# A change to a kernel

A Trainium2 kernel in raw Bass. Each change is traced through the code before it is run; then its result is given, and at the end why.

## The inputs

The reference program's inputs, by name, type and shape:

~~~text
x: float32 [64, 128, 256]
adj: float32 [128, 128]
L0_gnn_Wq: float32 [256, 256]
L0_gnn_Wk: float32 [256, 256]
L0_gnn_Wv: float32 [256, 256]
L1_gnn_w_qkv: float32 [256, 768]
L1_gnn_w_proj: float32 [256, 256]
L1_gnn_b_proj: float32 [256]
L1_gnn_ln_gamma: float32 [256]
L1_gnn_ln_beta: float32 [256]
~~~

## The kernel

This version passes the check below.

~~~python
import concourse.bass as bass
from concourse import mybir
from contextlib import ExitStack
def gnn_two_layer_kernel(nc, x, adj, wq0, wk0, wv0, w_qkv, w_proj, b_proj, gamma, beta, out):
    fp32 = mybir.dt.float32
    f32r = mybir.dt.float32r
    ALU = mybir.AluOpType
    ACT = mybir.ActivationFunctionType
    BATCH, N, D = x.shape
    H = 8
    HD = D // H
    S = 2
    C = D // 128
    R = 128 // HD
    J = S * C
    PAIRS = BATCH // S
    HALF = C * S * N // 2
    EPS = 1e-5
    SCALE = float(HD) ** -0.5
    MASKED = 1e30
    LOOP_FROM, LOOP_TO = 6, PAIRS - 2
    x_pairs = x.rearrange("(p s) n d -> p n s d", s=S)
    out_pairs = out.rearrange("(p s) n d -> p n s d", s=S)
    ctx = ExitStack()
    with ctx:
        def sb(name, shape, dt=fp32):
            return ctx.enter_context(nc.sbuf_tensor(name, shape, dt))
        def sem(name):
            return ctx.enter_context(nc.semaphore(name))
        wq0_sb = sb("wq0_sb", [128, C, D])
        wk0_sb = sb("wk0_sb", [128, C, D])
        wv0_sb = sb("wv0_sb", [128, C, D])
        wqkv_sb = sb("wqkv_sb", [128, C, 3 * D])
        wproj_sb = sb("wproj_sb", [128, C, D])
        adj_sb = sb("adj_sb", [N, N])
        bias_bc = sb("bias_bc", [128, D])
        bias2 = sb("bias2", [128, S, D])
        gamma_bc = sb("gamma_bc", [128, D])
        beta_bc = sb("beta_bc", [128, D])
        beta2 = sb("beta2", [128, S, D])
        ident = sb("ident", [128, 128])
        mask_sb = sb("mask_sb", [N, N])
        eps_c = sb("eps_c", [128, S])
        mhalf_c = sb("mhalf_c", [128, S])
        m_hi = sb("m_hi", [128, C, D], f32r)
        m_lo = sb("m_lo", [128, C, D], f32r)
        wu_hi = sb("wu_hi", [128, C, S, D + N], f32r)
        wu_lo = sb("wu_lo", [128, C, S, D + N], f32r)
        wqk_hi = sb("wqk_hi", [128, C, 2 * D], f32r)
        wqk_lo = sb("wqk_lo", [128, C, 2 * D], f32r)
        wv1_hi = sb("wv1_hi", [128, C, D], f32r)
        wv1_lo = sb("wv1_lo", [128, C, D], f32r)
        wp_hi = sb("wp_hi", [128, C, D], f32r)
        wp_lo = sb("wp_lo", [128, C, D], f32r)
        x_sb = [sb(f"x_sb{b}", [N, S, D]) for b in range(2)]
        xT_hi = sb("xT_hi", [128, C, S, N], f32r)
        xT_lo = sb("xT_lo", [128, C, S, N], f32r)
        v0_sb = sb("v0_sb", [N, S, D])
        relm = sb("relm", [N, S, N])
        sq_junk = sb("sq_junk", [N, S, N])
        ssq = sb("ssq", [N, S])
        rnorm = sb("rnorm", [N, S])
        y0 = sb("y0", [N, S, D])
        st0 = sb("st0", [N, S, 6])
        mv0 = sb("mv0", [N, S, 2])
        ve0 = sb("ve0", [N, S])
        rstd0 = sb("rstd0", [N, S])
        x1 = [sb(f"x1_{b}", [N, S, D]) for b in range(2)]
        x1b = [sb(f"x1b_{b}", [N, S, D]) for b in range(2)]
        x1T_hi = sb("x1T_hi", [128, C, S, N], f32r)
        x1T_lo = sb("x1T_lo", [128, C, S, N], f32r)
        qT = sb("qT", [128, C, S, N])
        kT = sb("kT", [128, C, S, N])
        v1 = [sb(f"v1_{b}", [N, S, D]) for b in range(2)]
        nmax = sb("nmax", [N, R, J])
        rsum = sb("rsum", [N, R, J])
        rinv = sb("rinv", [N, R, J])
        prob = [sb(f"prob{b}", [N, R, J, N]) for b in range(2)]
        pT = sb("pT", [N, R, J, N])
        oT_hi = sb("oT_hi", [128, S, C, N], f32r)
        oT_lo = sb("oT_lo", [128, S, C, N], f32r)
        o_sb = sb("o_sb", [N, S, D])
        ores = sb("ores", [N, S, D])
        og = sb("og", [N, S, D])
        y1 = sb("y1", [N, S, D])
        st1 = sb("st1", [N, S, 6])
        mv1 = sb("mv1", [N, S, 2])
        ve1 = sb("ve1", [N, S])
        rstd1 = sb("rstd1", [N, S])
        st2 = sb("st2", [N, S, 6])
        mv2 = sb("mv2", [N, S, 2])
        ve2 = sb("ve2", [N, S])
        rstd2 = sb("rstd2", [N, S])
        x2 = [sb(f"x2_{b}", [N, S, D]) for b in range(2)]
        score = [ctx.enter_context(nc.psum_tensor(f"score{r}", [128, J, N], fp32)) for r in range(R)]
        work = [ctx.enter_context(nc.psum_tensor(f"work{b}", [128, 512], fp32)) for b in range(4)]
        vr_bank, v1_bank, rt_bank = [work[0], work[1]], work[2], work[3]
        o0_bank, xT_bank, pT_bank = work[0], work[1], [work[2], work[3], work[1], work[0]]
        u_bank, ot_bank, x1T_bank, pr_bank = work[2], work[3], work[0], work[1]
        q_bank, k_bank = work[3], work[2]
        weights_loaded = sem("weights_loaded")
        ident_zeroed = sem("ident_zeroed")
        ident_ready = sem("ident_ready")
        pool_consts = sem("pool_consts")
        m_made = sem("m_made")
        wvT_made = sem("wvT_made")
        setup_step = sem("setup_step")
        setup_done = sem("setup_done")
        x_loaded = [sem(f"x_loaded{b}") for b in range(2)]
        x2_stored = [sem(f"x2_stored{b}") for b in range(2)]
        xT_made = sem("xT_made")
        u_made = sem("u_made")
        vr_made = [sem(f"vr_made{s}") for s in range(S)]
        rel_made = sem("rel_made")
        o0_made = sem("o0_made")
        x1T_made = sem("x1T_made")
        q_made = sem("q_made")
        k_made = sem("k_made")
        v1_made = sem("v1_made")
        scores_made = sem("scores_made")
        pT_made = [sem(f"pT_made{r}") for r in range(R)]
        oT_made = sem("oT_made")
        pr_made = sem("pr_made")
        xT_hi_done = sem("xT_hi_done")
        u_hi_done = sem("u_hi_done")
        v0_done = [sem(f"v0_done{s}") for s in range(S)]
        ssq_done = sem("ssq_done")
        x1T_hi_done = sem("x1T_hi_done")
        q_done = sem("q_done")
        k_done = sem("k_done")
        v1_done = sem("v1_done")
        exp_done = [sem(f"exp_done{r}") for r in range(R)]
        pT_done = [sem(f"pT_done{r}") for r in range(R)]
        oT_hi_done = sem("oT_hi_done")
        xT_lo_done = sem("xT_lo_done")
        u_lo_done = sem("u_lo_done")
        relm_done = [sem(f"relm_done{s}") for s in range(S)]
        y0_done = sem("y0_done")
        st0_done = sem("st0_done")
        mv0_done = sem("mv0_done")
        x1_done = sem("x1_done")
        x1T_lo_done = sem("x1T_lo_done")
        max_done = [sem(f"max_done{r}") for r in range(R)]
        rinv_done = [sem(f"rinv_done{r}") for r in range(R)]
        oT_lo_done = sem("oT_lo_done")
        o_done = sem("o_done")
        st1_done = sem("st1_done")
        mv1_done = sem("mv1_done")
        og_done = sem("og_done")
        y1_done = sem("y1_done")
        st2_done = sem("st2_done")
        mv2_done = sem("mv2_done")
        x2_done = sem("x2_done")
        rnorm_done = sem("rnorm_done")
        ve0_done = sem("ve0_done")
        rstd0_done = sem("rstd0_done")
        x1b_done = sem("x1b_done")
        prob_done = [sem(f"prob_done{r}") for r in range(R)]
        ores_done = sem("ores_done")
        ve1_done = sem("ve1_done")
        rstd1_done = sem("rstd1_done")
        ve2_done = sem("ve2_done")
        rstd2_done = sem("rstd2_done")
        def wait(eng, semaphore, count):
            if not (isinstance(count, int) and count <= 0):
                eng.wait_ge(semaphore, count)
        def counts(eng, t):
            kept = {}
            def count(c):
                if isinstance(t, int):
                    return min(t + c, PAIRS)
                if c not in kept:
                    kept[c] = eng.snap(t + c)
                return kept[c]
            return count
        def dma_count(eng, t, c, b):
            if isinstance(t, int):
                return 8 * (t + c - b) + 16
            return eng.snap(8 * t + (8 * (c - b) + 16))
        def run_steps(eng, step):
            for t in range(LOOP_FROM):
                step(t, t % 2)
            with eng.Fori(LOOP_FROM, LOOP_TO - 1, 2) as t:
                step(t, 0)
                step(t + 1, 1)
            for t in range(LOOP_TO, PAIRS + 3):
                step(t, t % 2)
        def present(t, c):
            return not isinstance(t, int) or 0 <= t + c < PAIRS
        block = ctx.enter_context(nc.Block())
        @block.sync
        def _(sp):
            for dst, src in ((adj_sb, adj),
                             (wq0_sb, wq0.rearrange("(c p) n -> p c n", p=128)),
                             (wk0_sb, wk0.rearrange("(c p) n -> p c n", p=128)),
                             (wv0_sb, wv0.rearrange("(c p) n -> p c n", p=128)),
                             (wqkv_sb, w_qkv.rearrange("(c p) n -> p c n", p=128)),
                             (wproj_sb, w_proj.rearrange("(c p) n -> p c n", p=128)),
                             (bias_bc, b_proj.rearrange("(a n) -> a n", a=1).to_broadcast([128, D])),
                             (gamma_bc, gamma.rearrange("(a n) -> a n", a=1).to_broadcast([128, D])),
                             (beta_bc, beta.rearrange("(a n) -> a n", a=1).to_broadcast([128, D]))):
                sp.dma_start(dst[:], src).then_inc(weights_loaded, 16)
            for b in range(2):
                sp.dma_start(x_sb[b][:], x_pairs[b]).then_inc(x_loaded[b], 16)
            def step(t, b):
                count = counts(sp, t)
                if present(t, 2):
                    wait(sp, y0_done, count(1))
                    sp.dma_start(x_sb[b][:], x_pairs[t + 2]).then_inc(x_loaded[b], 16)
                if present(t, -3):
                    wait(sp, x2_done, count(-2))
                    sp.dma_start(out_pairs[t - 3], x2[1 - b][:]).then_inc(x2_stored[1 - b], 16)
            run_steps(sp, step)
            for b in range(2):
                sp.wait_ge(x2_stored[b], 16 * PAIRS // 2)
        @block.gpsimd
        def _(pool):
            nc.gpsimd.memset(ident[:], 0.0).then_inc(ident_zeroed, 1)
            nc.gpsimd.memset(eps_c[:], EPS).then_inc(pool_consts, 1)
            nc.gpsimd.memset(mhalf_c[:], -0.5).then_inc(pool_consts, 1)
            pool.wait_ge(ident_zeroed, 1)
            nc.gpsimd.affine_select(out=ident[:], in_=ident[:], compare_op=ALU.not_equal, fill=1.0, base=0,
                                    pattern=[[-1, 128]], channel_multiplier=1).then_inc(ident_ready, 1)
            pool.wait_ge(pool_consts, 2)
            pool.wait_ge(setup_done, 1)
            def inv_sqrt(mv, ve, ve_done, rstd, rstd_done, mv_ready, value):
                wait(pool, mv_ready, value)
                nc.gpsimd.tensor_tensor(ve[:], mv[:, :, 1], eps_c[:], ALU.add).then_inc(ve_done, 1)
                wait(pool, ve_done, value)
                nc.gpsimd.tensor_tensor(rstd[:], ve[:], mhalf_c[:], ALU.pow).then_inc(rstd_done, 1)
            def step(t, b):
                count = counts(pool, t)
                A, B, CC = present(t, 0), present(t, -1), present(t, -2)
                def normalise(r, c):
                    p = prob[(1 - b) if c == 0 else b]
                    wait(pool, rinv_done[r], count(c))
                    nc.gpsimd.tensor_tensor(p[:, r], p[:, r], rinv[:, r].unsqueeze(2).to_broadcast([N, J, N]),
                                            ALU.mult).then_inc(prob_done[r], 1)
                if CC:
                    normalise(R - 1, -1)
                if A:
                    wait(pool, ssq_done, count(1))
                    nc.gpsimd.tensor_tensor(rnorm[:], ssq[:], mhalf_c[:], ALU.pow).then_inc(rnorm_done, 1)
                if present(t, -3):
                    inv_sqrt(mv2, ve2, ve2_done, rstd2, rstd2_done, mv2_done, count(-2))
                if A:
                    inv_sqrt(mv0, ve0, ve0_done, rstd0, rstd0_done, mv0_done, count(1))
                if B:
                    wait(pool, x1_done, count(0))
                    wait(pool, ores_done, count(-2))
                    nc.gpsimd.tensor_tensor(x1b[1 - b][:], x1[1 - b][:], beta2[:], ALU.add).then_inc(x1b_done, 1)
                if B:
                    normalise(0, 0)
                    normalise(1, 0)
                if CC:
                    wait(pool, o_done, count(-1))
                    nc.gpsimd.tensor_tensor(ores[:], o_sb[:], x1b[b][:], ALU.add).then_inc(ores_done, 1)
                    inv_sqrt(mv1, ve1, ve1_done, rstd1, rstd1_done, mv1_done, count(-1))
                if B:
                    normalise(2, 0)
            run_steps(pool, step)
        @block.scalar
        def _(act):
            act.wait_ge(setup_done, 1)
            def copy_xT(count):
                wait(act, xT_made, count(2))
                nc.scalar.copy(xT_hi[:].rearrange("p c s n -> p (c s n)"), xT_bank[:]).then_inc(xT_hi_done, 1)
            def copy_u(count):
                wait(act, u_made, count(2))
                nc.scalar.copy(wu_hi[:, :, :, D:D + N],
                               u_bank[:].rearrange("p (c s n) -> p c s n", c=C, s=S)).then_inc(u_hi_done, 1)
            def step(t, b):
                count = counts(act, t)
                A, B, CC, NEXT = present(t, 0), present(t, -1), present(t, -2), present(t, 1)
                def copy_v0(s):
                    wait(act, relm_done[s], count(1))
                    wait(act, o0_made, count(0))
                    nc.scalar.copy(v0_sb[:, s], vr_bank[s][:, 0:D]).then_inc(v0_done[s], 1)
                def copy_pT(r):
                    wait(act, pT_made[r], count(-1))
                    wait(act, oT_made, count(-2))
                    nc.scalar.copy(pT[:, r].rearrange("p j n -> p (j n)"), pT_bank[r][:]).then_inc(pT_done[r], 1)
                def exps(r):
                    wait(act, max_done[r], count(0))
                    wait(act, pT_made[r], count(-2))
                    for j in range(J):
                        last = nc.scalar.activation(prob[1 - b][:, r, j], score[r][:, j], ACT.Exp,
                                                    bias=nmax[:, r, j:j + 1], scale=-1.0,
                                                    accum_out=rsum[:, r, j:j + 1])
                    last.then_inc(exp_done[r], 1)
                if A:
                    copy_v0(0)
                    copy_v0(1)
                if B:
                    wait(act, v1_made, count(0))
                    wait(act, oT_made, count(-2))
                    nc.scalar.copy(v1[1 - b][:].rearrange("p s n -> p (s n)"), v1_bank[:]).then_inc(v1_done, 1)
                if A:
                    wait(act, rel_made, count(1))
                    for s in range(S):
                        last = nc.scalar.activation(sq_junk[:, s], rt_bank[:, s * N:(s + 1) * N], ACT.Square,
                                                    accum_out=ssq[:, s:s + 1])
                    last.then_inc(ssq_done, 1)
                if NEXT:
                    copy_xT(count)
                if CC:
                    for r in range(R):
                        copy_pT(r)
                if B:
                    exps(0)
                if CC:
                    wait(act, oT_made, count(-1))
                    wait(act, pr_made, count(-2))
                    nc.scalar.copy(oT_hi[:].rearrange("p s c n -> p (s c n)"), ot_bank[:]).then_inc(oT_hi_done, 1)
                if NEXT:
                    copy_u(count)
                if A:
                    wait(act, x1T_made, count(1))
                    nc.scalar.copy(x1T_hi[:].rearrange("p c s n -> p (c s n)"), x1T_bank[:]).then_inc(x1T_hi_done, 1)
                if B:
                    exps(1)
                    exps(2)
                if A:
                    wait(act, q_made, count(1))
                    nc.scalar.copy(qT[:].rearrange("p c s n -> p (c s n)"), q_bank[:]).then_inc(q_done, 1)
                if B:
                    exps(3)
                if A:
                    wait(act, k_made, count(1))
                    nc.scalar.copy(kT[:].rearrange("p c s n -> p (c s n)"), k_bank[:]).then_inc(k_done, 1)
            copy_xT(lambda c: 1)
            copy_u(lambda c: 1)
            run_steps(act, step)
        @block.vector
        def _(dve):
            steps = [0]
            def in_turn(instruction):
                steps[0] += 1
                instruction.then_inc(setup_step, 1)
                dve.wait_ge(setup_step, steps[0])
            def split(hi, lo, full):
                in_turn(nc.vector.tensor_copy(hi, full))
                in_turn(nc.vector.tensor_tensor(lo, full, hi.bitcast(fp32), ALU.subtract))
            dve.wait_ge(weights_loaded, 9 * 16)
            dve.wait_ge(ident_ready, 1)
            nc.vector.tensor_scalar(mask_sb[:], adj_sb[:], 0.0, MASKED, ALU.is_equal, ALU.mult)
            nc.vector.tensor_copy(bias2[:], bias_bc[:].unsqueeze(1).to_broadcast([128, S, D]))
            nc.vector.tensor_copy(beta2[:], beta_bc[:].unsqueeze(1).to_broadcast([128, S, D]))
            in_turn(nc.vector.tensor_scalar(wqkv_sb[:, :, 0:D], wqkv_sb[:, :, 0:D], -SCALE, None, ALU.mult))
            split(wqk_hi[:], wqk_lo[:], wqkv_sb[:, :, 0:2 * D])
            split(wv1_hi[:], wv1_lo[:], wqkv_sb[:, :, 2 * D:3 * D])
            split(wp_hi[:], wp_lo[:], wproj_sb[:])
            dve.wait_ge(m_made, 1)
            split(m_hi[:], m_lo[:], work[0][:].rearrange("p (c n) -> p c n", c=C))
            dve.wait_ge(wvT_made, 1)
            for s in range(S):
                split(wu_hi[:, :, s, 0:D], wu_lo[:, :, s, 0:D], work[1][:].rearrange("p (c n) -> p c n", c=C))
            nc.vector.memset(st0[:], 0.0).then_inc(setup_done, 1)
            def split_xT(value):
                wait(dve, xT_hi_done, value)
                nc.vector.tensor_tensor(xT_lo[:].rearrange("p c s n -> p (c s n)"), xT_bank[:],
                                        xT_hi[:].bitcast(fp32).rearrange("p c s n -> p (c s n)"),
                                        ALU.subtract).then_inc(xT_lo_done, 1)
            def split_u(value):
                wait(dve, u_hi_done, value)
                nc.vector.tensor_tensor(wu_lo[:, :, :, D:D + N],
                                        u_bank[:].rearrange("p (c s n) -> p c s n", c=C, s=S),
                                        wu_hi[:, :, :, D:D + N].bitcast(fp32), ALU.subtract).then_inc(u_lo_done, 1)
            split_xT(1)
            split_u(1)
            def step(t, b):
                count = counts(dve, t)
                def norm_stats(y, st, mv, st_done, mv_done, value):
                    for s in range(S):
                        last = nc.vector.bn_stats(st[:, s], y[:, s])
                    last.then_inc(st_done, 1)
                    dve.wait_ge(setup_done, 1)
                    wait(dve, st_done, value)
                    for s in range(S):
                        last = nc.vector.bn_aggr(mv[:, s], st[:, s])
                    last.then_inc(mv_done, 1)
                def maxes(r):
                    dve.wait_ge(setup_done, 1)
                    if r == 0:
                        wait(dve, scores_made, count(0))
                    for j in range(J):
                        last = nc.vector.tensor_tensor_reduce(out=score[r][:, j], in0=score[r][:, j], in1=mask_sb[:],
                                                              scale=1.0, scalar=3e38, op0=ALU.add, op1=ALU.min,
                                                              accum_out=nmax[:, r, j:j + 1])
                    last.then_inc(max_done[r], 1)
                def inverses(r, c):
                    wait(dve, exp_done[r], count(c))
                    wait(dve, prob_done[r], count(c - 1))
                    nc.vector.reciprocal(rinv[:, r], rsum[:, r]).then_inc(rinv_done[r], 1)
                def mask_rel(s):
                    wait(dve, vr_made[s], count(1))
                    nc.vector.tensor_tensor(relm[:, s], vr_bank[s][:, D:D + N], adj_sb[:],
                                            ALU.mult).then_inc(relm_done[s], 1)
                A, B, CC, NEXT = present(t, 0), present(t, -1), present(t, -2), present(t, 1)
                LAST = present(t, -3)
                if A:
                    mask_rel(0)
                    mask_rel(1)
                if CC:
                    inverses(R - 1, -1)
                if LAST:
                    wait(dve, og_done, count(-2))
                    wait(dve, rstd1_done, count(-2))
                    wait(dve, ores_done, count(-2))
                    for s in range(S):
                        last = nc.vector.scalar_tensor_tensor(y1[:, s], og[:, s], rstd1[:, s:s + 1], ores[:, s],
                                                              ALU.mult, ALU.add)
                    last.then_inc(y1_done, 1)
                    wait(dve, y1_done, count(-2))
                    norm_stats(y1, st2, mv2, st2_done, mv2_done, count(-2))
                if B:
                    maxes(0)
                if NEXT:
                    split_xT(count(2))
                if A:
                    wait(dve, o0_made, count(1))
                    wait(dve, rnorm_done, count(1))
                    for s in range(S):
                        last = nc.vector.scalar_tensor_tensor(y0[:, s], o0_bank[:, s * D:(s + 1) * D], rnorm[:, s:s + 1],
                                                              x_sb[b][:, s], ALU.mult, ALU.add)
                    last.then_inc(y0_done, 1)
                    wait(dve, y0_done, count(1))
                    norm_stats(y0, st0, mv0, st0_done, mv0_done, count(1))
                if B:
                    maxes(1)
                if A:
                    wait(dve, rstd0_done, count(1))
                    wait(dve, x1b_done, count(-1))
                    for s in range(S):
                        last = nc.vector.tensor_scalar(x1[b][:, s], y0[:, s], mv0[:, s, 0:1], rstd0[:, s:s + 1],
                                                       ALU.subtract, ALU.mult)
                    last.then_inc(x1_done, 1)
                if LAST:
                    wait(dve, rstd2_done, count(-2))
                    wait(dve, x2_stored[1 - b], dma_count(dve, t, -5, 1 - b))
                    for s in range(S):
                        last = nc.vector.tensor_scalar(x2[1 - b][:, s], y1[:, s], mv2[:, s, 0:1], rstd2[:, s:s + 1],
                                                       ALU.subtract, ALU.mult)
                    last.then_inc(x2_done, 1)
                if CC:
                    wait(dve, oT_hi_done, count(-1))
                    nc.vector.tensor_tensor(oT_lo[:].rearrange("p s c n -> p (s c n)"), ot_bank[:],
                                            oT_hi[:].bitcast(fp32).rearrange("p s c n -> p (s c n)"),
                                            ALU.subtract).then_inc(oT_lo_done, 1)
                if B:
                    inverses(0, 0)
                    maxes(2)
                if A:
                    wait(dve, x1T_hi_done, count(1))
                    nc.vector.tensor_tensor(x1T_lo[:].rearrange("p c s n -> p (c s n)"), x1T_bank[:],
                                            x1T_hi[:].bitcast(fp32).rearrange("p c s n -> p (c s n)"),
                                            ALU.subtract).then_inc(x1T_lo_done, 1)
                if NEXT:
                    split_u(count(2))
                if B:
                    maxes(3)
                    inverses(1, 0)
                if CC:
                    wait(dve, pr_made, count(-1))
                    wait(dve, ores_done, count(-2))
                    nc.vector.tensor_tensor(o_sb[:].rearrange("p s n -> p (s n)"), pr_bank[:],
                                            bias2[:].rearrange("p s n -> p (s n)"), ALU.add).then_inc(o_done, 1)
                    wait(dve, o_done, count(-1))
                    norm_stats(o_sb, st1, mv1, st1_done, mv1_done, count(-1))
                    wait(dve, mv1_done, count(-1))
                    for s in range(S):
                        last = nc.vector.scalar_tensor_tensor(og[:, s], o_sb[:, s], mv1[:, s, 0:1], gamma_bc[:],
                                                              ALU.subtract, ALU.mult)
                    last.then_inc(og_done, 1)
                if B:
                    inverses(2, 0)
            run_steps(dve, step)
        @block.tensor
        def _(pe):
            pe.wait_ge(weights_loaded, 9 * 16)
            pe.wait_ge(ident_ready, 1)
            for a in range(C):
                for e in range(C):
                    last = nc.tensor.matmul(work[0][:, a * D:(a + 1) * D], wq0_sb[:, e, a * 128:(a + 1) * 128],
                                            wk0_sb[:, e, :], start=(e == 0), stop=(e == C - 1))
            last.then_inc(m_made, 1)
            for c in range(C):
                for e in range(C):
                    last = nc.tensor.transpose(work[1][:, c * D + e * 128:c * D + (e + 1) * 128],
                                               wv0_sb[:, e, c * 128:(c + 1) * 128], ident[:])
            last.then_inc(wvT_made, 1)
            pe.wait_ge(setup_done, 1)
            def matmul_split(bank, passes, before_last=None):
                for n, (l, r) in enumerate(passes):
                    if n == 2 and before_last is not None:
                        before_last()
                    for c in range(C):
                        last = nc.tensor.matmul(bank, l(c), r(c), start=(n == 0 and c == 0),
                                                stop=(n == 2 and c == C - 1))
                return last
            def weights_times(bank, w_hi, w_lo, at, a_hi, a_lo, before_last=None):
                def weights(w):
                    return lambda c: w[:, c, at:at + 128]
                def tokens(a):
                    return lambda c: a[:, c].rearrange("p s n -> p (s n)")
                return matmul_split(bank, [(weights(w_hi), tokens(a_hi)), (weights(w_lo), tokens(a_hi)),
                                           (weights(w_hi), tokens(a_lo))], before_last)
            def transpose_x(src, bank, made):
                for c in range(C):
                    for s in range(S):
                        last = nc.tensor.transpose(bank[:, (c * S + s) * N:(c * S + s + 1) * N],
                                                   src[:, s, c * 128:(c + 1) * 128], ident[:])
                last.then_inc(made, 1)
            def project_u(u, count):
                if u == 0:
                    wait(pe, xT_hi_done, count(2))
                last = weights_times(u_bank[:, u * S * N:(u + 1) * S * N], m_hi, m_lo, u * 128, xT_hi, xT_lo,
                                     lambda: wait(pe, xT_lo_done, count(2)) if u == 0 else None)
                if u == C - 1:
                    last.then_inc(u_made, 1)
            pe.wait_ge(x_loaded[0], 16)
            transpose_x(x_sb[0], xT_bank, xT_made)
            for u in range(C):
                project_u(u, lambda c: c - 1)
            def step(t, b):
                count = counts(pe, t)
                def scores(s, c):
                    j = s * C + c
                    for r in range(R):
                        last = nc.tensor.matmul(score[r][:, j], qT[HD * r:HD * (r + 1), c, s, :],
                                                kT[HD * r:HD * (r + 1), c, s, :], start=True, stop=True)
                    return last
                def transpose_probs(r):
                    wait(pe, prob_done[r], count(-1))
                    for j in range(J):
                        last = nc.tensor.transpose(pT_bank[r][:, j * N:(j + 1) * N], prob[b][:, r, j], ident[:])
                    last.then_inc(pT_made[r], 1)
                def values1(s):
                    last = matmul_split(v1_bank[:, s * D:(s + 1) * D],
                                        [(lambda c: x1T_hi[:, c, s], lambda c: wv1_hi[:, c]),
                                         (lambda c: x1T_hi[:, c, s], lambda c: wv1_lo[:, c]),
                                         (lambda c: x1T_lo[:, c, s], lambda c: wv1_hi[:, c])])
                    if s == S - 1:
                        last.then_inc(v1_made, 1)
                def values_rel(s):
                    if s == 0:
                        wait(pe, u_hi_done, count(1))
                    else:
                        wait(pe, o_done, count(-2))
                    last = matmul_split(vr_bank[s][:, 0:D + N],
                                        [(lambda c: xT_hi[:, c, s], lambda c: wu_hi[:, c, s]),
                                         (lambda c: xT_lo[:, c, s], lambda c: wu_hi[:, c, s]),
                                         (lambda c: xT_hi[:, c, s], lambda c: wu_lo[:, c, s])],
                                        lambda: wait(pe, u_lo_done, count(1)) if s == 0 else None)
                    last.then_inc(vr_made[s], 1)
                A, B, CC, NEXT = present(t, 0), present(t, -1), present(t, -2), present(t, 1)
                if A:
                    values_rel(0)
                    values_rel(1)
                if B:
                    for r in range(R):
                        wait(pe, exp_done[r], count(-1))
                    wait(pe, q_done, count(0))
                    wait(pe, k_done, count(0))
                    scores(0, 0)
                    scores(0, 1)
                    values1(0)
                    values1(1)
                if A:
                    for s in range(S):
                        wait(pe, relm_done[s], count(1))
                        last = nc.tensor.transpose(rt_bank[:, s * N:(s + 1) * N], relm[:, s], ident[:])
                    last.then_inc(rel_made, 1)
                if B:
                    scores(1, 0)
                    scores(1, 1).then_inc(scores_made, 1)
                if NEXT:
                    wait(pe, x_loaded[1 - b], dma_count(pe, t, 1, 1 - b))
                    wait(pe, v0_done[1], count(1))
                    transpose_x(x_sb[1 - b], xT_bank, xT_made)
                if A:
                    for s in range(S):
                        wait(pe, v0_done[s], count(1))
                        last = nc.tensor.matmul(o0_bank[:, s * D:(s + 1) * D], relm[:, s], v0_sb[:, s],
                                                start=True, stop=True)
                    last.then_inc(o0_made, 1)
                if CC:
                    wait(pe, v1_done, count(0))
                    transpose_probs(0)
                    wait(pe, ssq_done, count(1))
                    transpose_probs(1)
                    wait(pe, xT_lo_done, count(2))
                    if not A:
                        wait(pe, o_done, count(-2))
                    transpose_probs(2)
                    wait(pe, y0_done, count(1))
                    transpose_probs(3)
                if NEXT:
                    if CC:
                        wait(pe, pT_done[0], count(-1))
                    elif B:
                        wait(pe, v1_done, count(0))
                    project_u(0, count)
                if CC:
                    for r in range(R):
                        wait(pe, pT_done[r], count(-1))
                    for s in range(S):
                        for c in range(C):
                            j = s * C + c
                            for r in range(R):
                                h = c * R + r
                                last = nc.tensor.matmul(ot_bank[HD * r:HD * (r + 1), j * N:(j + 1) * N],
                                                        v1[b][:, s, h * HD:(h + 1) * HD], pT[:, r, j],
                                                        start=True, stop=True)
                    last.then_inc(oT_made, 1)
                if NEXT:
                    for u in range(1, C):
                        project_u(u, count)
                if A:
                    wait(pe, x1_done, count(1))
                    transpose_x(x1[b], x1T_bank, x1T_made)
                if CC:
                    wait(pe, oT_hi_done, count(-1))
                    for s in range(S):
                        last = matmul_split(pr_bank[:, s * D:(s + 1) * D],
                                            [(lambda c: oT_hi[:, s, c], lambda c: wp_hi[:, c]),
                                             (lambda c: oT_hi[:, s, c], lambda c: wp_lo[:, c]),
                                             (lambda c: oT_lo[:, s, c], lambda c: wp_hi[:, c])],
                                            lambda: wait(pe, oT_lo_done, count(-1)) if s == 0 else None)
                    last.then_inc(pr_made, 1)
                if A:
                    wait(pe, x1T_hi_done, count(1))
                    for part, bank, made in ((0, q_bank, q_made), (1, k_bank, k_made)):
                        if part == 1:
                            wait(pe, u_lo_done, count(2))
                        for u in range(C):
                            last = weights_times(bank[:, u * S * N:(u + 1) * S * N], wqk_hi, wqk_lo,
                                                 part * D + u * 128, x1T_hi, x1T_lo,
                                                 lambda: wait(pe, x1T_lo_done, count(1)) if part + u == 0 else None)
                        last.then_inc(made, 1)
            run_steps(pe, step)
_INS = ['x', 'adj', 'L0_gnn_Wq', 'L0_gnn_Wk', 'L0_gnn_Wv', 'L1_gnn_w_qkv', 'L1_gnn_w_proj',
        'L1_gnn_b_proj', 'L1_gnn_ln_gamma', 'L1_gnn_ln_beta']
_OUTS = [((64, 128, 256), 'float32')]
def kernel(**inputs):
    import numpy as _np
    import concourse.bacc as _bacc
    from concourse import mybir as _mybir
    from concourse.bass_utils import run_bass_kernel_spmd as _run
    nc = _bacc.Bacc("TRN2", target_bir_lowering=False, num_devices=1)
    arrays, args = {}, []
    for name in _INS:
        a = _np.ascontiguousarray(inputs[name])
        arrays[f"in_{name}_dram"] = a
        args.append(nc.dram_tensor(f"in_{name}_dram", a.shape, _mybir.dt.from_np(a.dtype), kind="ExternalInput").ap())
    for i, (shape, dtype) in enumerate(_OUTS):
        dt = _mybir.dt.from_np(_np.dtype(dtype))
        args.append(nc.dram_tensor(f"out_{i}_dram", shape, dt, kind="ExternalOutput").ap())
    gnn_two_layer_kernel(nc, *args)
    r = _run(nc, [arrays], core_ids=[0])
    got = tuple(r.results[0][f"out_{i}_dram"] for i in range(len(_OUTS)))
    return got[0]
~~~

## The check

Each version is built for the chip and then run in the instruction-level simulator with its race detector on. The run must end, and the outputs must be finite and agree with the reference within bounds. A version can fail by a data race, a semaphore race, a deadlock, NaN or inf, wrong values, a read of memory that it has not written, or a refusal by the build. The simulator fills memory that was never written with NaN and refuses most reads of bytes that still belong to an earlier tile.

## Change 1, to the kernel above

~~~diff
--- before.py
+++ after.py
@@ -33,10 +33,8 @@
         wqkv_sb = sb("wqkv_sb", [128, C, 3 * D])
         wproj_sb = sb("wproj_sb", [128, C, D])
         adj_sb = sb("adj_sb", [N, N])
-        bias_bc = sb("bias_bc", [128, D])
         bias2 = sb("bias2", [128, S, D])
         gamma_bc = sb("gamma_bc", [128, D])
-        beta_bc = sb("beta_bc", [128, D])
         beta2 = sb("beta2", [128, S, D])
         ident = sb("ident", [128, 128])
         mask_sb = sb("mask_sb", [N, N])
@@ -98,14 +96,29 @@
         o0_bank, xT_bank, pT_bank = work[0], work[1], [work[2], work[3], work[1], work[0]]
         u_bank, ot_bank, x1T_bank, pr_bank = work[2], work[3], work[0], work[1]
         q_bank, k_bank = work[3], work[2]
-        weights_loaded = sem("weights_loaded")
+        wqk0_loaded = sem("wqk0_loaded")
+        wv0_loaded = sem("wv0_loaded")
+        adj_loaded = sem("adj_loaded")
+        wqkv_loaded = sem("wqkv_loaded")
+        wproj_loaded = sem("wproj_loaded")
+        vectors_loaded = sem("vectors_loaded")
         ident_zeroed = sem("ident_zeroed")
         ident_ready = sem("ident_ready")
         pool_consts = sem("pool_consts")
+        mask_made = sem("mask_made")
         m_made = sem("m_made")
+        m_hi_done = sem("m_hi_done")
+        m_lo_done = sem("m_lo_done")
         wvT_made = sem("wvT_made")
-        setup_step = sem("setup_step")
-        setup_done = sem("setup_done")
+        wvT_hi_done = sem("wvT_hi_done")
+        wvT_lo_done = sem("wvT_lo_done")
+        wq_scaled = sem("wq_scaled")
+        wqk_hi_done = sem("wqk_hi_done")
+        wqk_lo_done = sem("wqk_lo_done")
+        wv1_hi_done = sem("wv1_hi_done")
+        wv1_lo_done = sem("wv1_lo_done")
+        wp_hi_done = sem("wp_hi_done")
+        wp_lo_done = sem("wp_lo_done")
         x_loaded = [sem(f"x_loaded{b}") for b in range(2)]
         x2_stored = [sem(f"x2_stored{b}") for b in range(2)]
         xT_made = sem("xT_made")
@@ -187,21 +200,27 @@
                 step(t, t % 2)
         def present(t, c):
             return not isinstance(t, int) or 0 <= t + c < PAIRS
+        def first(t, c):
+            return isinstance(t, int) and t == c
         block = ctx.enter_context(nc.Block())
         @block.sync
         def _(sp):
-            for dst, src in ((adj_sb, adj),
-                             (wq0_sb, wq0.rearrange("(c p) n -> p c n", p=128)),
-                             (wk0_sb, wk0.rearrange("(c p) n -> p c n", p=128)),
-                             (wv0_sb, wv0.rearrange("(c p) n -> p c n", p=128)),
-                             (wqkv_sb, w_qkv.rearrange("(c p) n -> p c n", p=128)),
-                             (wproj_sb, w_proj.rearrange("(c p) n -> p c n", p=128)),
-                             (bias_bc, b_proj.rearrange("(a n) -> a n", a=1).to_broadcast([128, D])),
-                             (gamma_bc, gamma.rearrange("(a n) -> a n", a=1).to_broadcast([128, D])),
-                             (beta_bc, beta.rearrange("(a n) -> a n", a=1).to_broadcast([128, D]))):
-                sp.dma_start(dst[:], src).then_inc(weights_loaded, 16)
-            for b in range(2):
-                sp.dma_start(x_sb[b][:], x_pairs[b]).then_inc(x_loaded[b], 16)
+            def chunks(w):
+                return w.rearrange("(c p) n -> p c n", p=128)
+            def on_all_rows(v):
+                return v.rearrange("(a n) -> a n", a=1).to_broadcast([128, D])
+            sp.dma_start(wq0_sb[:], chunks(wq0)).then_inc(wqk0_loaded, 16)
+            sp.dma_start(wk0_sb[:], chunks(wk0)).then_inc(wqk0_loaded, 16)
+            sp.dma_start(x_sb[0][:], x_pairs[0]).then_inc(x_loaded[0], 16)
+            sp.dma_start(wv0_sb[:], chunks(wv0)).then_inc(wv0_loaded, 16)
+            sp.dma_start(adj_sb[:], adj).then_inc(adj_loaded, 16)
+            sp.dma_start(wqkv_sb[:], chunks(w_qkv)).then_inc(wqkv_loaded, 16)
+            sp.dma_start(x_sb[1][:], x_pairs[1]).then_inc(x_loaded[1], 16)
+            sp.dma_start(wproj_sb[:], chunks(w_proj)).then_inc(wproj_loaded, 16)
+            sp.dma_start(gamma_bc[:], on_all_rows(gamma)).then_inc(vectors_loaded, 16)
+            for s in range(S):
+                sp.dma_start(bias2[:, s], on_all_rows(b_proj)).then_inc(vectors_loaded, 16)
+                sp.dma_start(beta2[:, s], on_all_rows(beta)).then_inc(vectors_loaded, 16)
             def step(t, b):
                 count = counts(sp, t)
                 if present(t, 2):
@@ -221,8 +240,9 @@
             pool.wait_ge(ident_zeroed, 1)
             nc.gpsimd.affine_select(out=ident[:], in_=ident[:], compare_op=ALU.not_equal, fill=1.0, base=0,
                                     pattern=[[-1, 128]], channel_multiplier=1).then_inc(ident_ready, 1)
+            pool.wait_ge(wqkv_loaded, 16)
+            nc.gpsimd.tensor_scalar(wqkv_sb[:, :, 0:D], wqkv_sb[:, :, 0:D], -SCALE, None, ALU.mult).then_inc(wq_scaled, 1)
             pool.wait_ge(pool_consts, 2)
-            pool.wait_ge(setup_done, 1)
             def inv_sqrt(mv, ve, ve_done, rstd, rstd_done, mv_ready, value):
                 wait(pool, mv_ready, value)
                 nc.gpsimd.tensor_tensor(ve[:], mv[:, :, 1], eps_c[:], ALU.add).then_inc(ve_done, 1)
@@ -248,6 +268,8 @@
                 if B:
                     wait(pool, x1_done, count(0))
                     wait(pool, ores_done, count(-2))
+                    if first(t, 1):
+                        pool.wait_ge(vectors_loaded, 5 * 16)
                     nc.gpsimd.tensor_tensor(x1b[1 - b][:], x1[1 - b][:], beta2[:], ALU.add).then_inc(x1b_done, 1)
                 if B:
                     normalise(0, 0)
@@ -261,7 +283,8 @@
             run_steps(pool, step)
         @block.scalar
         def _(act):
-            act.wait_ge(setup_done, 1)
+            def split_hi(hi, full, done):
+                nc.scalar.copy(hi, full).then_inc(done, 1)
             def copy_xT(count):
                 wait(act, xT_made, count(2))
                 nc.scalar.copy(xT_hi[:].rearrange("p c s n -> p (c s n)"), xT_bank[:]).then_inc(xT_hi_done, 1)
@@ -291,6 +314,12 @@
                 if A:
                     copy_v0(0)
                     copy_v0(1)
+                    if first(t, 0):
+                        act.wait_ge(wqkv_loaded, 16)
+                        split_hi(wv1_hi[:], wqkv_sb[:, :, 2 * D:3 * D], wv1_hi_done)
+                    if first(t, 1):
+                        act.wait_ge(wproj_loaded, 16)
+                        split_hi(wp_hi[:], wproj_sb[:], wp_hi_done)
                 if B:
                     wait(act, v1_made, count(0))
                     wait(act, oT_made, count(-2))
@@ -329,33 +358,20 @@
                     wait(act, k_made, count(1))
                     nc.scalar.copy(kT[:].rearrange("p c s n -> p (c s n)"), k_bank[:]).then_inc(k_done, 1)
             copy_xT(lambda c: 1)
+            act.wait_ge(m_made, 1)
+            split_hi(m_hi[:], work[0][:].rearrange("p (c n) -> p c n", c=C), m_hi_done)
+            act.wait_ge(wvT_made, 1)
+            for s in range(S):
+                split_hi(wu_hi[:, :, s, 0:D], work[3][:].rearrange("p (c n) -> p c n", c=C), wvT_hi_done)
             copy_u(lambda c: 1)
+            act.wait_ge(wq_scaled, 1)
+            split_hi(wqk_hi[:], wqkv_sb[:, :, 0:2 * D], wqk_hi_done)
             run_steps(act, step)
         @block.vector
         def _(dve):
-            steps = [0]
-            def in_turn(instruction):
-                steps[0] += 1
-                instruction.then_inc(setup_step, 1)
-                dve.wait_ge(setup_step, steps[0])
-            def split(hi, lo, full):
-                in_turn(nc.vector.tensor_copy(hi, full))
-                in_turn(nc.vector.tensor_tensor(lo, full, hi.bitcast(fp32), ALU.subtract))
-            dve.wait_ge(weights_loaded, 9 * 16)
-            dve.wait_ge(ident_ready, 1)
-            nc.vector.tensor_scalar(mask_sb[:], adj_sb[:], 0.0, MASKED, ALU.is_equal, ALU.mult)
-            nc.vector.tensor_copy(bias2[:], bias_bc[:].unsqueeze(1).to_broadcast([128, S, D]))
-            nc.vector.tensor_copy(beta2[:], beta_bc[:].unsqueeze(1).to_broadcast([128, S, D]))
-            in_turn(nc.vector.tensor_scalar(wqkv_sb[:, :, 0:D], wqkv_sb[:, :, 0:D], -SCALE, None, ALU.mult))
-            split(wqk_hi[:], wqk_lo[:], wqkv_sb[:, :, 0:2 * D])
-            split(wv1_hi[:], wv1_lo[:], wqkv_sb[:, :, 2 * D:3 * D])
-            split(wp_hi[:], wp_lo[:], wproj_sb[:])
-            dve.wait_ge(m_made, 1)
-            split(m_hi[:], m_lo[:], work[0][:].rearrange("p (c n) -> p c n", c=C))
-            dve.wait_ge(wvT_made, 1)
-            for s in range(S):
-                split(wu_hi[:, :, s, 0:D], wu_lo[:, :, s, 0:D], work[1][:].rearrange("p (c n) -> p c n", c=C))
-            nc.vector.memset(st0[:], 0.0).then_inc(setup_done, 1)
+            def split_lo(lo, full, hi, hi_done, done, value=1):
+                dve.wait_ge(hi_done, value)
+                nc.vector.tensor_tensor(lo, full, hi.bitcast(fp32), ALU.subtract).then_inc(done, 1)
             def split_xT(value):
                 wait(dve, xT_hi_done, value)
                 nc.vector.tensor_tensor(xT_lo[:].rearrange("p c s n -> p (c s n)"), xT_bank[:],
@@ -367,6 +383,12 @@
                                         u_bank[:].rearrange("p (c s n) -> p c s n", c=C, s=S),
                                         wu_hi[:, :, :, D:D + N].bitcast(fp32), ALU.subtract).then_inc(u_lo_done, 1)
             split_xT(1)
+            split_lo(m_lo[:], work[0][:].rearrange("p (c n) -> p c n", c=C), m_hi[:], m_hi_done, m_lo_done)
+            for s in range(S):
+                split_lo(wu_lo[:, :, s, 0:D], work[3][:].rearrange("p (c n) -> p c n", c=C), wu_hi[:, :, s, 0:D],
+                         wvT_hi_done, wvT_lo_done, s + 1)
+            dve.wait_ge(adj_loaded, 16)
+            nc.vector.tensor_scalar(mask_sb[:], adj_sb[:], 0.0, MASKED, ALU.is_equal, ALU.mult).then_inc(mask_made, 1)
             split_u(1)
             def step(t, b):
                 count = counts(dve, t)
@@ -374,13 +396,13 @@
                     for s in range(S):
                         last = nc.vector.bn_stats(st[:, s], y[:, s])
                     last.then_inc(st_done, 1)
-                    dve.wait_ge(setup_done, 1)
+                    dve.wait_ge(mask_made, 1)
                     wait(dve, st_done, value)
                     for s in range(S):
                         last = nc.vector.bn_aggr(mv[:, s], st[:, s])
                     last.then_inc(mv_done, 1)
                 def maxes(r):
-                    dve.wait_ge(setup_done, 1)
+                    dve.wait_ge(mask_made, 1)
                     if r == 0:
                         wait(dve, scores_made, count(0))
                     for j in range(J):
@@ -401,6 +423,10 @@
                 if A:
                     mask_rel(0)
                     mask_rel(1)
+                    if first(t, 0):
+                        split_lo(wqk_lo[:], wqkv_sb[:, :, 0:2 * D], wqk_hi[:], wqk_hi_done, wqk_lo_done)
+                    if first(t, 1):
+                        split_lo(wp_lo[:], wproj_sb[:], wp_hi[:], wp_hi_done, wp_lo_done)
                 if CC:
                     inverses(R - 1, -1)
                 if LAST:
@@ -460,7 +486,11 @@
                 if B:
                     maxes(3)
                     inverses(1, 0)
-                if CC:
+                if first(t, 0):
+                    split_lo(wv1_lo[:], wqkv_sb[:, :, 2 * D:3 * D], wv1_hi[:], wv1_hi_done, wv1_lo_done)
+                if CC:
+                    if first(t, 2):
+                        dve.wait_ge(vectors_loaded, 5 * 16)
                     wait(dve, pr_made, count(-1))
                     wait(dve, ores_done, count(-2))
                     nc.vector.tensor_tensor(o_sb[:].rearrange("p s n -> p (s n)"), pr_bank[:],
@@ -477,19 +507,6 @@
             run_steps(dve, step)
         @block.tensor
         def _(pe):
-            pe.wait_ge(weights_loaded, 9 * 16)
-            pe.wait_ge(ident_ready, 1)
-            for a in range(C):
-                for e in range(C):
-                    last = nc.tensor.matmul(work[0][:, a * D:(a + 1) * D], wq0_sb[:, e, a * 128:(a + 1) * 128],
-                                            wk0_sb[:, e, :], start=(e == 0), stop=(e == C - 1))
-            last.then_inc(m_made, 1)
-            for c in range(C):
-                for e in range(C):
-                    last = nc.tensor.transpose(work[1][:, c * D + e * 128:c * D + (e + 1) * 128],
-                                               wv0_sb[:, e, c * 128:(c + 1) * 128], ident[:])
-            last.then_inc(wvT_made, 1)
-            pe.wait_ge(setup_done, 1)
             def matmul_split(bank, passes, before_last=None):
                 for n, (l, r) in enumerate(passes):
                     if n == 2 and before_last is not None:
@@ -518,10 +535,25 @@
                                      lambda: wait(pe, xT_lo_done, count(2)) if u == 0 else None)
                 if u == C - 1:
                     last.then_inc(u_made, 1)
+            pe.wait_ge(wqk0_loaded, 2 * 16)
+            for a in range(C):
+                for e in range(C):
+                    last = nc.tensor.matmul(work[0][:, a * D:(a + 1) * D], wq0_sb[:, e, a * 128:(a + 1) * 128],
+                                            wk0_sb[:, e, :], start=(e == 0), stop=(e == C - 1))
+            last.then_inc(m_made, 1)
+            pe.wait_ge(ident_ready, 1)
             pe.wait_ge(x_loaded[0], 16)
             transpose_x(x_sb[0], xT_bank, xT_made)
+            pe.wait_ge(wv0_loaded, 16)
+            for c in range(C):
+                for e in range(C):
+                    last = nc.tensor.transpose(work[3][:, c * D + e * 128:c * D + (e + 1) * 128],
+                                               wv0_sb[:, e, c * 128:(c + 1) * 128], ident[:])
+            last.then_inc(wvT_made, 1)
+            pe.wait_ge(m_lo_done, 1)
             for u in range(C):
                 project_u(u, lambda c: c - 1)
+            pe.wait_ge(wvT_lo_done, S)
             def step(t, b):
                 count = counts(pe, t)
                 def scores(s, c):
@@ -564,6 +596,8 @@
                     wait(pe, k_done, count(0))
                     scores(0, 0)
                     scores(0, 1)
+                    if first(t, 1):
+                        pe.wait_ge(wv1_lo_done, 1)
                     values1(0)
                     values1(1)
                 if A:
@@ -621,6 +655,8 @@
                     transpose_x(x1[b], x1T_bank, x1T_made)
                 if CC:
                     wait(pe, oT_hi_done, count(-1))
+                    if first(t, 2):
+                        pe.wait_ge(wp_lo_done, 1)
                     for s in range(S):
                         last = matmul_split(pr_bank[:, s * D:(s + 1) * D],
                                             [(lambda c: oT_hi[:, s, c], lambda c: wp_hi[:, c]),
@@ -630,6 +666,8 @@
                     last.then_inc(pr_made, 1)
                 if A:
                     wait(pe, x1T_hi_done, count(1))
+                    if first(t, 0):
+                        pe.wait_ge(wqk_lo_done, 1)
                     for part, bank, made in ((0, q_bank, q_made), (1, k_bank, k_made)):
                         if part == 1:
                             wait(pe, u_lo_done, count(2))
~~~

### Trace

**1. Hunks in order.**
- Buffers: `bias_bc` and `beta_bc` go; `bias2` and `beta2` stay.
- Semaphores: `weights_loaded`, `setup_step`, `setup_done` go; six load semaphores and thirteen setup semaphores come. `first(t, c)` is added.
- SP: loads reordered; `bias2[:, s]` and `beta2[:, s]` filled by DMA.
- Pool: scales `wqkv_sb[:, :, 0:D]`; `vectors_loaded` wait before `x1b` at t=1.
- ACT: `split_hi` for m, wu (from `work[3]`), wqk, wv1 (t=0), wp (t=1).
- DVE: `split_lo` for the same; `mask_made`; the `st0` memset goes.
- PE: setup moved; wv0 transposes go to `work[3]`; waits on the lo semaphores.

**2. Numbers.** C=2, D=256, N=128, S=2, R=4, J=4, PAIRS=32, LOOP_FROM=6, LOOP_TO=30. `first` is true only for an integer t equal to 0, 1 or 2, all in the unrolled prologue. The loop body (t=6 to 29) and the tail keep their old waits.

**3. Loads on shared semaphores.** `wqk0_loaded` has two DMAs, and PE waits for 32. `vectors_loaded` has gamma plus two bias and two beta, five DMAs or 80; both waits ask for `5 * 16`. Only full totals are waited for, so partial completions cannot satisfy them. Each other load semaphore has one DMA and a wait of 16. `bias2[:, s]` is [128, 256], equal to its source.

**4. Waits lost with `setup_done`.** Who guards each reader now?
- `adj_sb`: DVE waits `adj_loaded` before the mask and before every `mask_rel`.
- `mask_sb`: written with `mask_made`; `maxes` waits for it.
- `ident`: PE waits `ident_ready` before its first transpose.
- `eps_c`, `mhalf_c`: `pool_consts` at 2 remains.
- `beta2`: first read by Pool at t=1, behind 80. `bias2` and `gamma_bc`: first read by DVE at t=2 in the CC branch, behind 80.
- `st0`: the memset was only a carrier; `bn_stats` writes both 6-element groups before `bn_aggr`, as it does for `st1`, which never had a memset.

**5. wqkv chain.** Pool waits `wqkv_loaded`, scales columns 0:256 in place and increments `wq_scaled`. ACT waits for it and writes `wqk_hi`; DVE waits `wqk_hi_done` and writes `wqk_lo`; PE waits `wqk_lo_done` at t=0 before q. The raw columns 512:768 go through `wqkv_loaded`, `wv1_hi_done`, `wv1_lo_done`, and PE waits before `values1(0)` at t=1. wproj goes the same way, with PE waiting at t=2. Pool operands are SBUF only, so its ban on PSUM is not touched.

**6. Can the new waits form a cycle?** PE: M matmuls, x transposes, wv0 transposes, wait `m_lo_done`. ACT: `copy_xT`, m_hi, wu twice, `copy_u`. DVE: `split_xT(1)`, m_lo, wu_lo twice, mask, `split_u(1)`. `m_lo_done` needs only `xT_made` and `m_made`, both issued before PE's wait. `copy_u` needs `u_made`, which PE reaches after `m_lo_done`. At t=0 DVE's wqk_lo needs ACT's pre-step copy, which stands behind `copy_u` and then waits for Pool's `wq_scaled`. At t=1 ACT's wp_hi follows `copy_v0`, which needs `relm_done` at 2; DVE gives that before its own wait on `wp_hi_done`. DVE's wv1_lo stands late in t=0, where ACT has long passed wv1_hi. No cycle appears.

**7. PSUM reuse by PE.** `work[0]` holds M until `values_rel(0)` at t=0; `m_lo_done` covers both readers. `work[1]` holds xT until `values_rel(1)`; `xT_lo_done` at 1 was awaited in `project_u`. `work[3]` holds wvT until the relm transposes at t=0; `pe.wait_ge(wvT_lo_done, S)` requires 2, which includes both ACT copies. `work[2]` alone takes u. PE writes never meet an open reader.

**8. ACT against DVE on one bank.** For M: ACT reads `work[0]` once, then DVE after `m_hi_done`; ordered. For xT and u the same holds. For wvT the loops are:
- ACT: `split_hi(wu_hi[:, :, s, 0:D], work[3]..., wvT_hi_done)`, s=0 then s=1.
- DVE: `split_lo(wu_lo[:, :, s, 0:D], work[3]..., wvT_hi_done, wvT_lo_done, s + 1)`.

ACT's s=0 copy brings `wvT_hi_done` to 1. DVE's s=0 subtract waits for 1 only, then reads all 2 KiB of `work[3]` on 128 partitions. ACT's s=1 copy reads the same 2 KiB and waits for nothing from DVE. Is anything ordering these two? ACT has no wait between its two copies, and DVE's wait for 2 comes only before its own s=1. Nothing orders them.

**9. Does read against read count?** The data are unchanged, so values alone would be unaffected in a plain memory model. The Trainium skill's PSUM page says two different engines on one bank and quadrant collide even when both only read, ScalarE read with VectorE read included, with an error and wrong data. The rest of the kernel respects this: `copy_v0` waits `relm_done[s]`, a DVE read of the same bank, where `vr_made[s]` would cover the data. Every other ACT/DVE pair on a bank is likewise serialised.

**10. Would they overlap in time?** ACT finishes m_hi and goes to wu s=0 while DVE does m_lo on `work[0]`. When ACT posts 1 it starts s=1 at once, and DVE, about done with m_lo, starts its s=0 read. Both stream 512 elements, so overlap is likely.

**11. Remaining points.** SBUF shrinks by 2 KiB per partition. Nineteen semaphores replace three, and the total stays near a hundred, under the 256 on the core, of which some are reserved. `wvT_hi_done` is raised by one engine in order, so a wait for 1 is met by one increment only. ACT already writes f32r outputs elsewhere. Pool's `tensor_scalar` has the same form as the former DVE one.

**12. Weighing.** Dataflow, counts and progress all close. The one open place is step 8: ACT's second copy and DVE's first subtract on `work[3]`, unordered in the same bank and quadrants. The forecast is a data race of the PSUM bank conflict kind, with doubt only over whether the checker counts two reads.

Verdict before the run: it fails with a data race (chance of passing: 39 in 100).

### Result

The version failed with a data race.

~~~text
PsumBankConflict: PSUM bank conflict (core 0): DVE READ(work3) and the earlier Activation READ(work3) both use PSUM bank 7, partitions 0-31, and nothing orders them: the earlier instruction is Activation instruction #4 and engine DVE is only synchronized with Activation instructions through #3.
Prior Instruction I-442 : ACT TensorCopy out=[dt.float32r@wu_hi_set+384:[[1536, 128], [768, 2], [1, 256]]] in=[dt.float32@work3_set:[[512, 128], [1, 512]]]  update:S[wvT_hi_done]++1
Current Instruction I-1064 : DVE TensorTensor wait:S[wvT_hi_done]>=1 out=[dt.float32r@wu_lo_set:[[1536, 128], [768, 2], [1, 256]]] in=[dt.float32@work3_set:[[512, 128], [1, 512]], dt.float32@wu_hi_set:[[1536, 128], [768, 2], [1, 256]]] op=AluOpType.subtract  update:S[wvT_lo_done]++1
~~~

## Trying a fix

Step 8 found it: DVE I-1064 waits for `wvT_hi_done` at 1, while Activation #4, I-442, reads the same `work3`, PSUM bank 7. The argument `s + 1` sets that first wait; the repair must make both DVE subtracts wait for both ACT copies.

~~~diff
--- before.py
+++ after.py
@@ -387,5 +387,5 @@
             for s in range(S):
                 split_lo(wu_lo[:, :, s, 0:D], work[3][:].rearrange("p (c n) -> p c n", c=C), wu_hi[:, :, s, 0:D],
-                         wvT_hi_done, wvT_lo_done, s + 1)
+                         wvT_hi_done, wvT_lo_done, S)
             dve.wait_ge(adj_loaded, 16)
             nc.vector.tensor_scalar(mask_sb[:], adj_sb[:], 0.0, MASKED, ALU.is_equal, ALU.mult).then_inc(mask_made, 1)
~~~

With S = 2, DVE's first subtract follows both ACT reads of `work[3]`. The second copy needs nothing from DVE, so no cycle arises, and `wvT_hi_done` reaches exactly 2. PE still waits for `wvT_lo_done` at 2 before it reuses the bank. The M, xT and u pairs already order ACT before DVE. What remains is a fault elsewhere in the reordered setup that this conflict hid; recounting the waits shows none. Chance of passing: 93 in 100.

The patched version passed the check.

The run confirms that the conflict on `work[3]` is gone and that the check finds no second fault behind it; the patched version was not run on a chip. The patch cures the fault: DVE's first subtract now follows both ACT copies. It gives up only the overlap of that subtract with ACT's second copy. The order could instead be put on ACT, whose second copy would wait for `wvT_lo_done` at 1, so the "must" before the patch is too strict; that form was not run.

## Why change 1 failed

By the Trainium skill's PSUM page, two engines in one bank and quadrant collide even when both only read. The passing kernel did both halves of this split on DVE, each followed by `dve.wait_ge(setup_step, steps[0])`, while ACT stood at `setup_done`.

On a chip, by that page, colliding readers mostly get wrong data and the run ends with status 1004. Overlap here is likely, not run.

The trace in hindsight. Step 8 decided it: the pair, the bank and the missing order are those of the message.

Two counts are false. Step 1: "thirteen setup semaphores"; the diff adds twelve, `mask_made` to `wp_lo_done`, beside six load semaphores. Step 11: "Nineteen semaphores replace three"; it is eighteen. The total stays near a hundred, so the limit is not in question. Step 2 is also wrong that the loop body and the tail keep their old waits: `norm_stats` and `maxes` wait there for `mask_made` in place of `setup_done`.

The result settles the doubt left in step 12: the checker does count two reads. The pass of the patched version agrees with steps 3 to 7 on load counts, progress and PE's bank reuse. The overlap in time of step 10 was not run on a chip.

To carry over. When work that one engine did alone is shared between two engines that use the same PSUM bank and quadrant, check that each access by one is ordered, either way round, with each access by the other, reads included. A wait that covers only the value consumed may leave a later read of the bank unordered.
